# A change to a kernel

A Trainium2 kernel in Tile. Each change is traced through the code before it is run; then its result is given, and at the end why.

## The inputs

From the reference program:

~~~python
kernel_name = 'mk_gnn_preln_d4_gnn_r16_3c1c4b'
~~~

The reference program's inputs, by name, type and shape:

~~~text
x: float32 [3125, 128]
src: int32 [100000]
dst: int32 [100000]
edge_type_16: int32 [100000]
edge_weight: float32 [100000]
L0_gnn_W1: float32 [128, 128]
L0_gnn_a_src1: float32 [4, 32]
L0_gnn_a_dst1: float32 [4, 32]
L0_gnn_b1: float32 [128]
L0_gnn_W2: float32 [128, 128]
L0_gnn_a_src2: float32 [4, 32]
L0_gnn_a_dst2: float32 [4, 32]
L0_gnn_b2: float32 [128]
L1_gnn_weights: float32 [4, 128, 128]
L2_gnn_Wself1: float32 [128, 128]
L2_gnn_Wneigh1: float32 [128, 128]
L2_gnn_b1: float32 [128]
L2_gnn_Wself2: float32 [128, 128]
L2_gnn_Wneigh2: float32 [128, 128]
L2_gnn_b2: float32 [128]
L2_gnn_Wself3: float32 [128, 128]
L2_gnn_Wneigh3: float32 [128, 128]
L2_gnn_b3: float32 [128]
L2_gnn_Wskip1: float32 [128, 128]
L2_gnn_Wskip2: float32 [128, 128]
L2_gnn_g1: float32 [128]
L2_gnn_beta1: float32 [128]
L2_gnn_g2: float32 [128]
L2_gnn_beta2: float32 [128]
L2_gnn_g3: float32 [128]
L2_gnn_beta3: float32 [128]
L2_gnn_a1: float32 []
L2_gnn_a2: float32 []
L2_gnn_a3: float32 []
L3_gnn_edge_emb_W: float32 [16, 32]
L3_gnn_msg_W: float32 [128, 160]
L3_gnn_msg_b: float32 [128]
L3_gnn_upd_W: float32 [128, 128]
L3_gnn_upd_b: float32 [128]
L3_gnn_ln_g: float32 [128]
L3_gnn_ln_b: float32 [128]
~~~

## The kernel

This version passes the check below. Parts that the changes do not touch are left out, as marked.

~~~python
from contextlib import ExitStack
import concourse.bass as bass
import concourse.tile as tile
from concourse import mybir
from concourse._compat import with_exitstack
F32 = mybir.dt.float32
BF16 = mybir.dt.bfloat16
I32 = mybir.dt.int32
U8 = mybir.dt.uint8
FP8 = mybir.dt.float8e4
AF = mybir.ActivationFunctionType
OP = mybir.AluOpType
AX = mybir.AxisListType
PSUM = bass.MemoryType.PSUM
DRAM = bass.MemoryType.DRAM
P = 128
N = 3125
NB = 25
NP = NB * P
TAIL = N - (NB - 1) * P
D = 128
E = 100000
ROWS = -(-E // P)
EP = ROWS * P
NT = 16
ET = 32
HEADS = 4
# ... lines 28 to 35 left out
GB = 5
# ... lines 37 to 40 left out
CAP = [8, 4, 3, 3] + 15 * [2] + 6 * [1]
N_SLOTS = [NB * c + NB * c % 2 for c in CAP]
BASE = [sum(N_SLOTS[:d]) * P for d in range(NB + 1)]
TABLE = BASE[NB] + 9 * NB * P
EC = 896
EPART = -(-E // EC)
EK = EC // P
ENDS = [min(ROWS, int((E * min(1.0, (d + 1) * P / N) ** 0.5 + 720) / P) + 1) for d in range(NB)]
LOW = [0] + [max(0, int((E * (d * P / N) ** 0.5 - 720) / P)) for d in range(1, NB)]
WIDE = 4
FIELDS = 8
ROOM = 32
FIRST = 5
# ... lines 54 to 60 stand in the diff
def row_bcast(ap, width):
    return bass.AP(tensor=ap.tensor, offset=ap.offset, ap=[[0, P], [1, width]])
class Gnn:
    def __init__(self, ctx, tc, a, out):
        self.tc, self.nc, self.a, self.out = tc, tc.nc, a, out
        self.const = ctx.enter_context(tc.tile_pool(name="const", bufs=1))
        self.fence = {}
        self.dram = ctx.enter_context(tc.tile_pool(name="dram", bufs=1, space=DRAM))
    def constants(self):
        nc, k = self.nc, self.const
        jp = k.tile([P, P], I32, name="jp")
        nc.gpsimd.iota(jp, pattern=[[1, P]], base=0, channel_multiplier=-1)
        self.ident = k.tile([P, P], F32, name="ident")
        nc.vector.tensor_scalar(self.ident, jp, 0.0, None, op0=OP.is_equal)
        self.ident16 = k.tile([P, P], BF16, name="ident16")
        nc.vector.tensor_copy(self.ident16, self.ident)
        self.after = k.tile([P, P], F32, name="after")
        nc.vector.tensor_scalar(self.after, jp, 0.0, None, op0=OP.is_gt)
        self.ones = k.tile([P, P], F32, name="ones")
        nc.vector.memset(self.ones, 1.0)
        self.lane = k.tile([P, P], F32, name="lane")
        nc.gpsimd.iota(self.lane, pattern=[[1, P]], base=0, channel_multiplier=0,
                       allow_small_or_imprecise_dtypes=True)
        self.part = k.tile([P, 1], F32, name="part")
        nc.gpsimd.iota(self.part, pattern=[[1, 1]], base=0, channel_multiplier=1,
                       allow_small_or_imprecise_dtypes=True)
        self.real = k.tile([P, 1], F32, name="real")
        nc.vector.tensor_scalar(self.real, self.part, float(TAIL), None, op0=OP.is_lt)
# ... lines 89 to 95 left out
    def clear_tail(self):
        last = self.x[:, NB - 1, :]
        self.nc.vector.tensor_scalar(last, last, self.real, None, op0=OP.mult)
    def to_block(self, pool, out, value):
        nc = self.nc
        whole = pool.tile(list(value.shape), I32, name="whole")
        nc.vector.tensor_copy(whole, value)
        nc.vector.tensor_scalar(whole, whole, 7, None, op0=OP.arith_shift_right)
        nc.vector.tensor_copy(out, whole)
    def scatter_sorted(self, work, psum, rec, key, nb, dst):
# ... lines 106 to 108 left out
        for b in range(nb):
            nc.vector.tensor_scalar(mask[b % 2], key, float(b), None, op0=OP.is_equal, op1=OP.add,
                                    accum_out=tot[:, b : b + 1])
# ... lines 112 to 114 left out
        both = work.tile([P, 2, nb], F32, name="both")
        nc.vector.tensor_copy(both, pre)
        upto = work.tile([P, nb], F32, name="upto")
        nc.vector.tensor_tensor_scan(upto, self.ones[:, :nb], both[:, 1, :], 0.0, op0=OP.mult, op1=OP.add)
        first = work.tile([P, nb], F32, name="first")
        nc.vector.tensor_sub(first, upto, both[:, 1, :])
        nc.vector.scalar_tensor_tensor(first, first, -1.0, both[:, 0, :], op0=OP.add, op1=OP.add)
        pos = work.tile([P, ROWS], F32, name="pos")
        nc.vector.memset(pos, 0.0)
        for b in range(nb):
            m = mask[b % 2]
            nc.vector.tensor_scalar(m, key, float(b), None, op0=OP.is_equal)
# ... lines 127 to 129 left out
            nc.vector.copy_predicated(pos, m.bitcast(I32), rank)
        idx = work.tile([P, ROWS], I32, name="idx")
        nc.vector.tensor_copy(idx, pos)
        self.scatter(dst, [(idx[:, c : c + 1], rec[:, c, :]) for c in range(ROWS)])
    def wait_for(self, ins, other):
        self.tc.add_manual_dep(ins, other.name,
                               mybir.DependencyInfo(mybir.DependencyClass.Sync, mybir.DependencyReason.DATA),
                               reason="rows are in place")
    def read(self, dma, table):
        self.wait_for(dma.ins, self.fence[table.tensor.name])
    def scatter(self, dst, parts, **bounds):
        nc, tc = self.nc, self.tc
        key = dst.tensor.name
        done = []
        for idx, rows in parts:
            st = nc.gpsimd.indirect_dma_start(
                out=dst, out_offset=bass.IndirectOffsetOnAxis(ap=idx, axis=0), in_=rows, in_offset=None, **bounds)
            tc.declare_no_dep(st.ins, group=key, reason="each row has a place of its own")
            tc.add_to_no_dep_group(key, st.ins)
# ... lines 149 to 153 left out
        self.fence[key] = fence.ins
    def sort_edges(self):
        nc, tc, a = self.nc, self.tc, self.a
        self.sorted = self.dram.tile([EP, 4], F32, name="sorted")
        halfway = self.dram.tile([EP, 4], F32, name="halfway")
        counts = self.dram.tile([NB, NB], F32, name="counts")
        with ExitStack() as s:
            work = s.enter_context(tc.tile_pool(name="sort", bufs=1))
            hot = s.enter_context(tc.tile_pool(name="hot", bufs=2))
            psum = s.enter_context(tc.tile_pool(name="sort_ps", bufs=1, space=PSUM))
            rec = work.tile([P, ROWS, 4], F32, name="rec")
            whole = E // ROWS
            rest = E - whole * ROWS
            key_s = work.tile([P, ROWS], F32, name="key_s")
            key_d = work.tile([P, ROWS], F32, name="key_d")
            for f, (name, dt, fill) in enumerate((("src", I32, 0), ("dst", I32, NP),
                                                  ("edge_type_16", I32, 0), ("edge_weight", F32, 0.0))):
                raw = work.tile([P, ROWS], dt, name="raw_" + name)
                nc.vector.memset(raw[:, rest:], fill)
                v = a[name]
                n16 = whole // 16 * 16
                for p0, p1 in ((0, n16), (n16, whole)):
# ... lines 176 to 182 left out
            per = 46
            pairs = psum.tile([NB, NB], F32, name="pairs")
            for c0 in range(0, ROWS, per):
                n = min(per, ROWS - c0)
                oh = [hot.tile([P, per, NB], BF16, name=f"oh{i}") for i in range(2)]
# ... lines 188 to 203 left out
    def slots(self, pool, work, psum, count, nb, n_slots, extra):
# ... lines 205 to 225 left out
        last = work.tile([P, nb], F32, name="last")
# ... lines 227 to 237 left out
        junk = work.tile([P, nb], F32, name="junk")
        for g in range(groups):
            at = slice(g, g + 1)
            nc.vector.tensor_scalar(junk, s_end, slot[:, at], None, op0=OP.is_le, op1=OP.add,
                                    accum_out=bucket[:, at])
# ... lines 243 to 255 left out
        ps = psum.tile([P, P], F32, name="spread_ps")
# ... lines 257 to 259 left out
        ps = psum.tile([P, P], F32, name="spread_ps")
        self.nc.tensor.transpose(ps, block, self.ident)
        self.nc.scalar.copy(out, ps)
    def slot_records(self, hot, row, g):
        r = hot.tile([P, P * 4], F32, name="records")
        self.read(self.nc.gpsimd.indirect_dma_start(
            out=r, out_offset=None, in_=self.sorted.rearrange("(r e) f -> r (e f)", e=P),
            in_offset=bass.IndirectOffsetOnAxis(ap=row[:, g : g + 1], axis=0)), self.sorted)
        return r.rearrange("p (e f) -> p e f", f=4)
    def plan_slots(self):
# ... lines 270 to 273 left out
        self.w_of = k.tile([P, g1 * P], F32, name="w_of")
# ... lines 275 to 281 left out
        with ExitStack() as s:
            work = s.enter_context(tc.tile_pool(name="plan", bufs=1))
            hot = s.enter_context(tc.tile_pool(name="plan2", bufs=2))
            psum = s.enter_context(tc.tile_pool(name="plan_ps", bufs=4, space=PSUM))
            db = work.tile([P, NB, NB], F32, name="db")
# ... lines 287 to 315 left out
        with ExitStack() as s:
            work = s.enter_context(tc.tile_pool(name="plan3", bufs=1))
            hot = s.enter_context(tc.tile_pool(name="plan4", bufs=2))
# ... lines 319 to 321 left out
            db = work.tile([P, NB], F32, name="db3")
# ... lines 323 to 340 left out
    def build_graph(self):
        nc, tc = self.nc, self.tc
        self.graph = self.dram.tile([NP * NB, 2 * P], F32, name="graph")
        per = 8
        with ExitStack() as s:
            hot = s.enter_context(tc.tile_pool(name="build", bufs=3))
# ... lines 347 to 350 left out
            def parts(prev):
                for k0 in range(0, SLOTS, per):
                    oh_s = hot.tile([P, per, P], F32, name="oh_s")
                    nc.vector.tensor_tensor(oh_s, bc(self.src_of[:, k0 : k0 + per, None], [P, per, P]),
                                            bc(self.lane[:, None, :], [P, per, P]), op=OP.is_equal)
                    oh_d = hot.tile([P, per, P], F32, name="oh_d")
                    nc.vector.tensor_tensor(oh_d, bc(self.dst_of[:, k0 : k0 + per, None], [P, per, P]),
                                            bc(self.lane[:, None, :], [P, per, P]), op=OP.is_equal)
                    oh_w = hot.tile([P, per, P], F32, name="oh_w")
# ... lines 360 to 364 left out
                            ps = psum.tile([P, 2, 2 * P], F32, name="ps")
# ... lines 366 to 374 left out
        one, row = 2 * P, NB * 2 * P
# ... lines 376 to 406 left out
    def copy(self, i, out, in_):
        if i % 2:
            self.nc.vector.tensor_copy(out, in_)
        else:
            self.nc.scalar.copy(out, in_)
# ... lines 412 to 442 left out
        ps = psum.tile([P, len(CH), 512], F32, name="ps_sum")
# ... lines 444 to 451 left out
    def survey_graph(self):
# ... lines 453 to 456 left out
        with ExitStack() as s:
            one = s.enter_context(tc.tile_pool(name="survey", bufs=1))
            stream = s.enter_context(tc.tile_pool(name="survey_g", bufs=3))
# ... lines 460 to 488 left out
    def attention(self, x, out, suffix):
        nc, tc = self.nc, self.tc
        G = NB * HEADS
        with ExitStack() as s:
# ... lines 493 to 497 left out
            bias = self.load(one, f"L0_gnn_b{suffix}", [P, 1], lambda v: v[:, None])
# ... lines 499 to 513 left out
            with ExitStack() as s2:
                tmp = s2.enter_context(tc.tile_pool(name="gat_max", bufs=1))
                stream = s2.enter_context(tc.tile_pool(name="gat_linked", bufs=3))
                psum = s2.enter_context(tc.tile_pool(name="gat_max_ps", bufs=3, space=PSUM))
                least = tmp.tile([P, HEADS], F32, name="least")
                rows = [tmp.tile([P, NP], F32, name=f"rows{i}") for i in range(HEADS)]
# ... lines 520 to 524 left out
                for b in range(NB):
                    m = stream.tile([P, NP], U8, name="m8")
                    nc.sync.dma_start(m, self.linked[b])
                    for i in range(HEADS):
                        junk = stream.tile([P, NP], BF16, name="junk", bufs=2)
                        nc.vector.tensor_tensor_reduce(junk, m, rows[i], 1.0, 0.0, op0=OP.mult, op1=OP.max,
                                                       accum_out=most[:, b, i : i + 1])
# ... lines 532 to 541 left out
            with ExitStack() as s2:
                tmp = s2.enter_context(tc.tile_pool(name="gat_w", bufs=1))
                stream = s2.enter_context(tc.tile_pool(name="gat_g", bufs=3))
# ... lines 545 to 590 left out
    def layer1(self):
        nc, tc = self.nc, self.tc
        with ExitStack() as s:
            one = s.enter_context(tc.tile_pool(name="l1", bufs=1))
            stream = s.enter_context(tc.tile_pool(name="l1_g", bufs=3))
# ... lines 596 to 616 left out
            for k in range(1, KL):
# ... lines 618 to 621 left out
                nc.vector.scalar_tensor_tensor(square, new, 1.0, v[k - 1], op0=OP.mult, op1=OP.mult,
                                               accum_out=alpha)
# ... lines 624 to 639 left out
    def layer2(self):
        nc, tc = self.nc, self.tc
        with ExitStack() as s:
            one = s.enter_context(tc.tile_pool(name="l2", bufs=1))
            stream = s.enter_context(tc.tile_pool(name="l2_g", bufs=3))
# ... lines 645 to 652 left out
            def sage(out, yT, i):
                wts = [self.load(one, f"L2_gnn_{m}{i}", [D, D]) for m in ("Wself", "Wneigh")]
                bias, gain, shift = (self.load_row(one, f"L2_gnn_{m}{i}") for m in ("b", "g", "beta"))
# ... lines 656 to 687 left out
    def layer3(self):
        nc, tc = self.nc, self.tc
        table = self.dram.tile([NB, P, NT, D], F32, name="messages")
        sums = self.dram.tile([SLOTS3, P, D], F32, name="sums")
        per = 8
        with ExitStack() as s:
# ... lines 694 to 698 left out
            with ExitStack() as s2:
                tmp = s2.enter_context(tc.tile_pool(name="l3_w", bufs=1))
                rows = s2.enter_context(tc.tile_pool(name="l3_rows", bufs=3))
# ... lines 702 to 711 left out
                for out, w, n, m in ((msgT, msg[:, :D], D, D), (updT, upd, D, D), (typeT, msg[:, D:], ET, D),
                                     (embT, emb, ET, NT)):
                    ps = psum.tile([P, 4, P], F32, name="ps4")
                    nc.tensor.transpose(ps[:n, 0, :m], w, self.ident[:m, :m])
# ... lines 716 to 723 left out
                def keep(q, n, ps):
                    for j in range(n):
                        r = rows.tile([P, NT, D], F32, name="r")
                        nc.vector.tensor_tensor(r, of_type, bc(ps[:, j, None, :], [P, NT, D]), op=OP.add)
                        nc.scalar.activation(r, r, AF.Relu)
                        nc.sync.dma_start(table[q + j], r)
                self.project(psum, [(hT, msgT)], keep)
            with ExitStack() as s2:
                hot = s2.enter_context(tc.tile_pool(name="l3_hot", bufs=3))
# ... lines 733 to 736 left out
                for k0 in range(0, SLOTS3, per):
                    oh = hot.tile([P, per, P], F32, name="oh3")
                    nc.vector.tensor_tensor(oh, bc(self.dst3_of[:, k0 : k0 + per, None], [P, per, P]),
                                            bc(self.lane[:, None, :], [P, per, P]), op=OP.is_equal)
                    m = hot.tile([P, per, D], F32, name="m3")
                    acc = acc_pool.tile([P, per, D], F32, name="acc3")
                    for j in range(per):
                        k = k0 + j
                        nc.gpsimd.indirect_dma_start(
                            out=m[:, j, :], out_offset=None, in_=table.rearrange("b p t f -> (b p t) f"),
                            in_offset=bass.IndirectOffsetOnAxis(ap=self.from3_of[:, k : k + 1], axis=0))
                        if j % 4 == 0:
                            ps = psum.tile([P, 4, D], F32, name="ps3")
                        nc.tensor.matmul(ps[:, j % 4, :], lhsT=oh[:, j, :], rhs=m[:, j, :], start=True, stop=True)
# ... lines 751 to 753 left out
                    nc.sync.dma_start(sums[k0 : k0 + per].rearrange("k p f -> p k f"), acc)
            with ExitStack() as s2:
# ... lines 756 to 758 left out
                for b in range(NB):
                    nc.gpsimd.indirect_dma_start(
                        out=agg[:, b, :], out_offset=None, in_=sums.rearrange("k p f -> (k p) f"),
                        in_offset=bass.IndirectOffsetOnAxis(ap=self.last3[:, b : b + 1], axis=0))
# ... lines 763 to 776 left out
class FastGnn(Gnn):
    def constants(self):
# ... lines 779 to 782 left out
        self.wide_dl = self.const.tile([P, sum(N_SLOTS[:WIDE])], BF16, name="wide_dl")
    def load_x(self):
        pass
    def split3(self, out, of, rest, engine=None):
        nc = self.nc
        engine = engine or nc.gpsimd
        hi, mid, lo = out
        nc.scalar.copy(hi, of)
        engine.tensor_tensor(rest, of, hi, op=OP.subtract)
        nc.scalar.copy(mid, rest)
        engine.tensor_tensor(lo, rest, mid, op=OP.subtract)
    def place_edges(self, placed):
        nc, tc, a = self.nc, self.tc, self.a
        self.table = self.dram.tile([TABLE, ROOM], BF16, name="table")
        self.types = self.dram.tile([1, EPART * EC], BF16, name="types")
        self.src_of = self.dram.tile([P, EPART, EK], I32, name="src_of")
        self.dst_of = self.dram.tile([P, EPART, EK], F32, name="dst_of")
        n_pair = (NB + 1) // 2
        A = EPART
        with ExitStack() as s:
            work = s.enter_context(tc.tile_pool(name="place", bufs=1))
            hot = s.enter_context(tc.tile_pool(name="place_hot", bufs=3))
            psum = s.enter_context(tc.tile_pool(name="place_ps", bufs=1, space=PSUM))
# ... lines 806 to 811 stand in the diff
            raw = {}
            loads = (("dst", I32, NP, 0, nc.sync), ("src", I32, 0, 0, nc.scalar), ("edge_weight", F32, 0.0, 0, nc.sync),
                     ("edge_type_16", I32, 0, 0, nc.scalar), ("dst_next", I32, NP, 1, nc.sync))
            for name, dt, fill, skip, queue in loads:
                raw[name] = t = tile("raw_" + name, dt)
                nc.gpsimd.memset(t[:, rest - skip :], fill)
                v = a[name[:3] if skip else name]
                queue.dma_start(t[:whole, :], v[skip : skip + whole * EC].rearrange("(p c) -> p c", c=EC))
                queue.dma_start(t[whole:, : rest - skip], v[whole * EC + skip :][None, :])
            nc.gpsimd.memset(rec, 0.0)
            per = BASE[NB] // P
            none = work.tile([P, 14 * ROOM], BF16, name="none")
            nc.gpsimd.memset(none, -1.0)
            nc.sync.dma_start(self.table[: BASE[NB]].rearrange("(p i r) f -> p i (r f)", p=P, r=14),
                              bc(none[:, None, :], [P, per // 14, 14 * ROOM]))
            number = tile("number")
            nc.gpsimd.iota(number, pattern=[[1, EC]], base=0, channel_multiplier=EC, allow_small_or_imprecise_dtypes=True)
            V = nc.vector
            whole_of = lambda name, of, op, n: V.tensor_scalar(name, of, n, None, op0=op)
            db_i, sb_i, pair_i = tile("db_i", I32), tile("sb_i", I32), tile("pair_i", I32)
            whole_of(db_i, raw["dst"], OP.arith_shift_right, 7)
            whole_of(sb_i, raw["src"], OP.arith_shift_right, 7)
            whole_of(pair_i, raw["src"], OP.arith_shift_right, 8)
            odd_i = tile("odd_i", I32)
            whole_of(odd_i, sb_i, OP.bitwise_and, 1)
            db, sb, pair, unit = tile("db"), tile("sb"), tile("pair"), tile("unit")
            V.tensor_copy(db, db_i)
            V.tensor_copy(pair, pair_i)
# ... lines 840 to 842 left out
            V.tensor_tensor(same[:, 1:], db[:, 1:], db[:, : EC - 1], op=OP.is_equal)
            ending = tile("ending")
            V.tensor_scalar(ending, db, db[:, EC - 1 :], None, op0=OP.is_equal)
            V.scalar_tensor_tensor(ending, pair, 1.0, ending, op0=OP.add, op1=OP.mult)
            tail = work.tile([A, n_pair], F32, name="tail")
            for b in range(n_pair):
                junk = hot.tile([A, EC], F32, name="mask")
                V.scalar_tensor_tensor(junk, ending, float(b + 1), unit, op0=OP.is_equal, op1=OP.mult,
                                       accum_out=tail[:, b : b + 1])
            row = psum.tile([P, P], F32, name="ps_small")
            nc.tensor.transpose(row[:, :A], bc(db[:, :1], [A, P]), self.ident[:A, :A])
            before = work.tile([A, A], F32, name="before")
            V.scalar_tensor_tensor(before, row[:A, :A], db[:, EC - 1 :], self.after[:A, :A], op0=OP.is_equal, op1=OP.mult)
            ps = psum.tile([P, P], F32, name="ps_small")
            nc.tensor.matmul(ps[:A, :n_pair], lhsT=before, rhs=tail, start=True, stop=True)
            carry = work.tile([A, n_pair], F32, name="carry")
            V.tensor_copy(carry, ps[:A, :n_pair])
            nc.scalar.copy(sb, sb_i)
            cap, base, step = tile("cap"), tile("base"), tile("step")
            V.tensor_scalar(cap, db, 24.0, 8.0, op0=OP.is_gt, op1=OP.mult)
            V.tensor_scalar(cap, cap, 1.0, None, op0=OP.add)
            V.tensor_scalar(base, db, float(N_SLOTS[-1]), None, op0=OP.mult)
            for d in range(NB - 1):
                for _ in range(CAP[d] - CAP[d + 1]):
                    V.scalar_tensor_tensor(cap, db, d + 0.5, cap, op0=OP.is_lt, op1=OP.add)
                more = N_SLOTS[d] - N_SLOTS[d + 1]
                if more:
                    V.tensor_scalar(step, db, d + 1.0, float(more), op0=OP.min, op1=OP.mult)
# ... lines 871 to 873 left out
            left, wrong = tile("left"), work.tile([A, 2], F32, name="wrong")
            d0, d1 = tile("d0"), tile("d1")
            nc.scalar.copy(d0, raw["dst"])
            nc.scalar.copy(d1, raw["dst_next"])
            V.scalar_tensor_tensor(left, d0, 0.0, d1, op0=OP.add, op1=OP.is_gt, accum_out=wrong[:, :1])
            rank = tile("rank")
            V.memset(rank, 1.0)
            for b in range(n_pair):
                mask = hot.tile([A, EC], F32, name="mask")
                V.scalar_tensor_tensor(mask, pair, float(b), unit, op0=OP.is_equal, op1=OP.mult)
                run = hot.tile([A, EC], F32, name="run")
                V.tensor_tensor_scan(run, same, mask, carry[:, b : b + 1], op0=OP.mult, op1=OP.add)
                V.copy_predicated(rank, mask.bitcast(I32), run)
            r_i, hi_i = tile("r_i", I32), tile("hi_i", I32)
# ... lines 888 to 896 left out
            lane, level = tile("lane_f"), tile("level_f")
            V.tensor_copy(lane, r_i)
            V.tensor_copy(level, hi_i)
            V.tensor_add(level, level, base)
            V.scalar_tensor_tensor(lane, level, float(P), lane, op0=OP.mult, op1=OP.add)
            V.tensor_scalar(lane, lane, float(TABLE - 1), 0.0, op0=OP.min, op1=OP.max)
            V.scalar_tensor_tensor(left, cap, -float(P), r, op0=OP.mult, op1=OP.add)
            V.tensor_scalar(left, left, 0.0, None, op0=OP.is_ge, op1=OP.add, accum_out=wrong[:, 1:])
            ps = psum.tile([P, P], F32, name="ps_small")
            nc.tensor.matmul(ps[:, :2], lhsT=self.ones[:A], rhs=wrong, start=True, stop=True)
            V.tensor_reduce(self.bad[:, 2:3], ps[:, :2], axis=AX.X, op=OP.add)
            V.copy_predicated(lane, bc(self.bad[:A, 2:3].bitcast(I32), [A, EC]), number)
            idx = placed.tile([P, EK, A], I32, name="idx")
            for q, n in ((0, 4), (4, EK - 4)):
                ps = psum2.tile([P, 4, A], F32, name="ps_idx")
                for j in range(n):
# ... lines 913 to 922 stand in the diff
                nc.scalar.copy(t, of_i)
                fields.append((f, t))
            t_type = tile("field_type", BF16)
            nc.scalar.copy(t_type, raw["edge_type_16"])
            fields.append((TYPE, t_type))
            for f, t in fields:
                ps = psum2.tile([P, EK, A], BF16, name="ps_rec")
                for j in range(EK):
                    nc.tensor.transpose(ps[:, j, :], t[:, j * P : (j + 1) * P], self.ident16[:A, :A])
                nc.scalar.copy(rec_of[:, :, :, f], ps)
            key = self.table.tensor.name
            self.placed = {}
            for c in ORDER:
                p, k = divmod(c, EK)
                st = nc.gpsimd.indirect_dma_start(
                    out=self.table, out_offset=bass.IndirectOffsetOnAxis(ap=idx[:, k, p : p + 1], axis=0),
                    in_=rec[:, (k * A + p) * FIELDS :][:, :ROOM], in_offset=None)
                tc.declare_no_dep(st.ins, group=key, reason="each row has a place of its own")
                tc.add_to_no_dep_group(key, st.ins)
                self.placed[c] = st.ins
            sums = work.tile([A, NB], F32, name="sums")
            for d in range(NB):
                V.tensor_scalar(left, db, d + 0.5, None, op0=OP.is_lt, op1=OP.add, accum_out=sums[:, d : d + 1])
            ps = psum.tile([P, P], F32, name="ps_small")
            nc.tensor.matmul(ps[:, :NB], lhsT=self.ones[:A], rhs=sums, start=True, stop=True)
            upto = work.tile([P, NB], F32, name="upto")
            V.tensor_copy(upto, ps[:, :NB])
            beyond = work.tile([P, 2, NB], F32, name="beyond")
            V.memset(beyond, 0.0)
            for d in range(NB):
# ... lines 953 to 958 left out
            nc.scalar.copy(s0, raw["src"])
            for to, dt, of in ((self.src_of, I32, s0), (self.dst_of, F32, d0)):
                out = work.tile([P, A, EK], dt, name="in_order")
                for q, n in ((0, 4), (4, EK - 4)):
                    ps = psum2.tile([P, 4, A], F32, name="ps_idx")
                    for j in range(n):
                        nc.tensor.transpose(ps[:, j, :], of[:, (q + j) * P : (q + j + 1) * P], self.ident[:A, :A])
                    nc.scalar.copy(out.rearrange("p a k -> p k a")[:, q : q + n], ps[:, :n])
                nc.sync.dma_start(to, out)
    def open_build(self, s, counts):
        nc, tc = self.nc, self.tc
        self.counts = counts.tile([P, NB, NP], FP8, name="counts8")
        self.weights = self.dram.tile([NB, P, NP], F32, name="weights")
        self.wide = self.dram.tile([2, sum(N_SLOTS[:WIDE]) * P], BF16, name="wide")
        one = self.b_one = s.enter_context(tc.tile_pool(name="build", bufs=1))
        self.b_slots = s.enter_context(tc.tile_pool(name="build_s", bufs=1))
        self.b_hot = s.enter_context(tc.tile_pool(name="build_hot", bufs=2))
        self.b_out = s.enter_context(tc.tile_pool(name="build_out", bufs=3))
        self.b_ps = s.enter_context(tc.tile_pool(name="build_ps", bufs=2, space=PSUM))
        self.b_keys = s.enter_context(tc.tile_pool(name="build_keys", bufs=1, space=PSUM))
        self.lane16 = one.tile([P, P, 2], BF16, name="lane16")
# ... lines 980 to 987 stand in the diff
        cap = CAP[db]
        n_slots = N_SLOTS[db]
# ... lines 990 to 996 stand in the diff
            ld = nc.sync.dma_start(r[:rows], self.table[BASE[db] + a * rows * P :][: rows * P].rearrange(
                "(s e) f -> s e f", e=P))
# ... lines 999 to 1006 stand in the diff
                    nc.scalar.copy(rowed[:rows, i], r[:rows, :, f])
                    nc.scalar.dma_start(self.wide[i, (at + a * rows) * P : (at + (a + 1) * rows) * P].rearrange(
                        "(s e) -> s e", e=P), rowed[:rows, i])
        if db < WIDE:
            nc.scalar.copy(self.wide_dl[:, at : at + n_slots], keys[:, DL, :n_slots])
        for x0 in range(0, n_slots, BATCH):
# ... lines 1013 to 1025 stand in the diff
                    break
                i, j = divmod(sb, 2)
                if j == c == 0:
                    ps = self.b_ps.tile([P, 2, 2, P], F32, name="ps_cw")
                if c == 0 and sb % 4 == 0:
                    w_out = self.b_out.tile([P, 4, P], F32, name="w_out")
                of = (slice(None), x // 2, slice(None), x % 2)
# ... lines 1033 to 1041 stand in the diff
                    nc.scalar.copy(w_out[:, q % 4 : q % 4 + n], ps[:, 1, :n])
                    if sb % 4 == 3 or sb == NB - 1:
# ... lines 1044 to 1051 stand in the diff
        nc, V = self.nc, self.nc.vector
        each = lambda v: bc(v[:, :n, None], [P, n, D])
        mean = pool.tile([P, GB], F32, name="mean")
        V.tensor_reduce(mean[:, :n], x, axis=AX.X, op=OP.add)
        V.tensor_scalar(mean[:, :n], mean[:, :n], 1.0 / D, None, op0=OP.mult)
        V.tensor_tensor(y, x, each(mean), op=OP.subtract)
        square = pool.tile([P, GB, D], F32, name="square")[:, :n]
        nc.scalar.activation(square, y, AF.Square)
        rstd = pool.tile([P, GB], F32, name="rstd")
        V.tensor_reduce(rstd[:, :n], square, axis=AX.X, op=OP.add)
# ... lines 1062 to 1064 left out
        V.tensor_tensor(y, y, each(rstd), op=OP.mult)
    def open_attention(self, one):
# ... lines 1067 to 1069 left out
        self.parts = one.tile([P, NB, HEADS, 3, F2], BF16, name="parts")
        self.wx = [one.tile([D, D + 2 * HEADS], F32, name=f"wx{i}") for i in range(2)]
        self.gat_bias = [self.load_row(one, f"L0_gnn_b{i + 1}") for i in range(2)]
    def attention_weights(self, tmp, suffix):
# ... lines 1074 to 1076 left out
        nc.scalar.copy(wx[:, :D], w)
        prod = tmp.tile([P, HEADS, HC], F32, name="prod")
        for i, name in enumerate(("src", "dst")):
# ... lines 1080 to 1082 left out
    def project_nodes(self, tmp, psum, suffix, g):
        nc = self.nc
        yT = tmp.tile([P, GB, P], F32, name="gat_xT")
        for q, n in ((0, 4), (4, 1)):
            ps = psum.tile([P, 4, P], F32, name="ps4")
            for j in range(n):
                nc.tensor.transpose(ps[:, j, :], self.x[:, g * GB + q + j, :], self.ident)
            nc.scalar.copy(yT[:, q : q + n], ps[:, :n])
        for q, n in ((0, 3), (3, 2)):
# ... lines 1092 to 1096 left out
            nc.scalar.copy(self.x[:, b : b + n], ps[:, :n, :D])
    def attention_factors(self, tmp, psum, suffix):
# ... lines 1099 to 1105 left out
        ps = psum.tile([P, 4, P], F32, name="ps4")[:, 0]
        nc.tensor.transpose(ps[: 2 * HEADS], ends.rearrange("p i h -> p (i h)"), self.ident)
        ends_of = tmp.tile([2 * HEADS, 1], F32, name="ends_of")
        nc.vector.tensor_reduce(ends_of, ps[: 2 * HEADS], axis=AX.X, op=OP.max)
        ps = psum.tile([P, 4, P], F32, name="ps4")[:, 0]
        nc.tensor.matmul(ps[:, : 2 * HEADS], lhsT=bc(ends_of, [2 * HEADS, P]),
                         rhs=self.ident[: 2 * HEADS, : 2 * HEADS], start=True, stop=True)
        nc.vector.tensor_copy(ends, ps[:, : 2 * HEADS])
        at = slice(suffix * HEADS, (suffix + 1) * HEADS)
# ... lines 1115 to 1132 left out
    def source_parts(self, tmp, g):
        nc = self.nc
        at = slice(g * GB, (g + 1) * GB)
        heads = lambda v: v.rearrange("p b (h c) -> p b h c", h=HEADS)
        r = tmp.tile([P, GB, HEADS, F2], F32, name="r")
        for i in range(2):
# ... lines 1139 to 1142 left out
            nc.scalar.copy(r[:, :, :, lo + HC], f)
        rest = tmp.tile([P, GB, HEADS, F2], F32, name="rest")
        self.split3([self.parts[:, at, :, i] for i in range(3)], r, rest, nc.vector)
    def attend(self, suffix, a, b, pools):
        nc = self.nc
        V = nc.vector
        stream, done, u_tile, acc_tile, row_of, most = pools
        n = b - a
        at, cols = slice(a, b), slice(a * P, b * P)
        parts, minus = self.parts, self.gat_small[3]
        u = done.tile([P, most, HEADS, F1], F32, name="u")[:, :n]
        acc = done.tile([P, most, HEADS, F2], F32, name="acc")[:, :n]
        for q in range(n):
            wide = u_tile()
            for sb in range(NB):
                nc.tensor.matmul(wide[:, : HEADS * 3 * F1], lhsT=self.counts[:, sb, (a + q) * P : (a + q + 1) * P],
                                 rhs=parts[:, sb, :, :, F1:], start=(sb == 0), stop=(sb == NB - 1))
            V.tensor_reduce(u[:, q], wide[:, : HEADS * 3 * F1].rearrange("p (h s f) -> p h f s", h=HEADS, s=3),
                            axis=AX.X, op=OP.add)
        for i in range(HEADS):
            row = row_of(lambda j: bc(self.sd[:, a + j, 1, i : i + 1], [P, P]), n)
            ps = acc_tile()
            for sb in range(NB):
                over = stream.tile([P, most * P], BF16, name="over")
                V.scalar_tensor_tensor(over[:, : n * P], row, minus[:, sb, i : i + 1], self.counts[:, sb, cols],
# ... lines 1168 to 1175 left out
        of = lambda i, m: bc(factor[:, at, i, :, None], [P, n, HEADS, m])
        V.tensor_tensor(u, u, acc[:, :, :, F1:], op=OP.subtract)
        V.tensor_tensor(u, u, of(3, F1), op=OP.mult)
        first = acc[:, :, :, :F1]
        V.tensor_tensor(first, first, of(2, F1), op=OP.mult)
        V.tensor_tensor(u, u, first, op=OP.add)
        V.tensor_tensor(first[:, :, :, :HC], heads(y), of(4, HC), op=OP.mult)
        nc.scalar.copy(first[:, :, :, HC], factor[:, at, 4])
        V.tensor_tensor(u, u, first, op=OP.add)
# ... lines 1185 to 1190 left out
    def graph_and_layer0(self, counts):
        nc, tc = self.nc, self.tc
        with ExitStack() as s:
            one = s.enter_context(tc.tile_pool(name="l0", bufs=1))
            self.open_attention(one)
            with ExitStack() as s2:
                tmp = s2.enter_context(tc.tile_pool(name="gat_h", bufs=1))
                two = s2.enter_context(tc.tile_pool(name="gat_r", bufs=2))
# ... lines 1199 to 1210 left out
            with ExitStack() as s2:
                stream = s2.enter_context(tc.tile_pool(name="gat_c", bufs=4))
# ... lines 1213 to 1230 left out
                with ExitStack() as s3:
                    tmp = s3.enter_context(tc.tile_pool(name="gat_h", bufs=1))
                    two = s3.enter_context(tc.tile_pool(name="gat_r", bufs=2))
# ... lines 1234 to 1239 left out
            with ExitStack() as s2:
                before = s2.enter_context(tc.tile_pool(name="l0_x", bufs=1))
                stream = s2.enter_context(tc.tile_pool(name="gat_c", bufs=8))
                rows = s2.enter_context(tc.tile_pool(name="gat_d", bufs=2))
# ... lines 1244 to 1246 left out
                x0 = before.tile([P, NB, D], F32, name="x0")
# ... lines 1248 to 1267 left out
    def layer1(self):
        nc, tc = self.nc, self.tc
        with ExitStack() as s:
# ... lines 1271 to 1292 left out
            stream = s.enter_context(tc.tile_pool(name="l1_g", bufs=3))
            for k in range(1, KL):
# ... lines 1295 to 1299 left out
                nc.vector.scalar_tensor_tensor(square, new, 1.0, v[k - 1], op0=OP.mult, op1=OP.mult,
                                               accum_out=alpha)
# ... lines 1302 to 1317 left out
    def layer2(self):
        nc, tc = self.nc, self.tc
        last = 3 * D
        with ExitStack() as s:
# ... lines 1322 to 1327 left out
            parts = one.tile([P, NB, last + 1], BF16, name="l2_parts")
# ... lines 1329 to 1331 left out
            rows = {}
# ... lines 1333 to 1340 left out
            def prepare(g, i):
# ... lines 1342 to 1364 left out
                rest = tmp.tile([P, GB, D], F32, name="rest")
                self.split3([parts[:, at, k * D : (k + 1) * D] for k in range(3)], z, rest)
            def finish(g, i):
                at = slice(g * GB, (g + 1) * GB)
                t = own[:, at]
                wide = lambda row: bc(row[:, None, :], [P, GB, D])
# ... lines 1371 to 1419 left out
    def layer3(self):
        nc, tc = self.nc, self.tc
        V = nc.vector
        pre = self.dram.tile([NP, D], F32, name="pre")
        PIECE = 16
        with ExitStack() as s:
# ... lines 1426 to 1441 left out
            with ExitStack() as s2:
                tmp = s2.enter_context(tc.tile_pool(name="l3_w", bufs=1))
                two = s2.enter_context(tc.tile_pool(name="l3_two", bufs=2))
# ... lines 1445 to 1464 left out
                whole, rest = (tmp.tile([3 * ET, D], F32, name=m) for m in ("whole_t", "rest_t"))
                V.tensor_tensor(whole, ps[: 3 * ET, 0, :], msg_b[: 3 * ET], op=OP.add)
                parts = [tmp.tile([3 * ET, D], BF16, name=f"type_part{i}") for i in range(3)]
# ... lines 1468 to 1470 left out
                for g in range(GN):
# ... lines 1472 to 1486 left out
                    rest = two.tile([P, GB, D], F32, name="rest")
# ... lines 1488 to 1490 left out
            hot = s.enter_context(tc.tile_pool(name="l3_hot", bufs=3))
            line = s.enter_context(tc.tile_pool(name="l3_line", bufs=2))
            psum = s.enter_context(tc.tile_pool(name="l3_ps2", bufs=2, space=PSUM))
            ps_one = s.enter_context(tc.tile_pool(name="l3_ps1", bufs=1, space=PSUM))
            keys = ps_one.tile([P, 512], F32, name="keys")
# ... lines 1496 to 1504 left out
            def leave(a, b):
# ... lines 1506 to 1511 left out
                whole = min(b, NB - 1)
# ... lines 1513 to 1522 left out
            def products():
                for d in range(WIDE):
                    at = sum(N_SLOTS[:d])
                    n_slots = CAP[d] * NB
                    of = keys[:, 200 * (d % 2) :][:, :n_slots]
                    nc.scalar.copy(of, self.wide_dl[:, at : at + n_slots])
                    agg = ps_one.tile([P, D], F32, name="agg_wide")
                    for x0 in range(0, n_slots, PIECE):
# ... lines 1531 to 1538 left out
                        for y0 in range(0, n, 4):
                            k = min(4, n - y0)
                            oh = hot.tile([P, 4, P], F32, name="oh_wide")
# ... lines 1542 to 1557 left out
            def fetches():
                agg, of = {}, {}
                left = list(range(WIDE, NB))
                gone = WIDE
                for c0 in range(LOW[WIDE], ROWS, PIECE):
                    n = min(PIECE, ROWS - c0)
                    typ = type_hot(self.types[:, c0 * P : (c0 + n) * P], n)
                    for y0 in range(0, n, 4):
# ... lines 1566 to 1568 left out
                        for j in range(k):
                            nc.gpsimd.indirect_dma_start(
                                out=m[:, j, :], out_offset=None, in_=pre,
                                in_offset=bass.IndirectOffsetOnAxis(ap=src_of[:, a + j : a + j + 1], axis=0))
# ... lines 1573 to 1608 left out
        whole = pool.tile([1, 1], I32, name="whole")
# ... lines 1610 to 1612 left out
            one = pool.tile([1, 1], F32, name="one")
            nc.vector.tensor_scalar(one, ps[:1], 0.5, None, op0=OP.is_gt)
            nc.vector.tensor_copy(whole, one)
        return nc.values_load(whole, min_val=0, max_val=1)
# ... lines 1617 to 1623 left out
            with tc.tile_pool(name="placed", bufs=1) as placed:
                g.place_edges(placed)
                counts = keep.enter_context(tc.tile_pool(name="counts", bufs=1, side="right"))
# ... lines 1627 to 1635 left out
            with tc.tile_pool(name="slots", bufs=1) as g.slot_pool:
# ... lines 1637 to 1674 left out
~~~

## The check

Each version is built for the chip and then run in the instruction-level simulator with its race detector on. The run must end, and the outputs must be finite and agree with the reference within bounds. A version can fail by a data race, a semaphore race, a deadlock, NaN or inf, wrong values, a read of memory that it has not written, or a refusal by the build. The simulator fills memory that was never written with NaN and refuses most reads of bytes that still belong to an earlier tile. Tile gives a tile its slot at its first write; tiles of one tag take their slots in the order in which the code first writes them, while other ready work may be reordered; a deadlock over slots is found when the kernel is built.

## Change 1, to the kernel above

~~~diff
--- before.py
+++ after.py
@@ -54,7 +54,7 @@
 ORDER = list(range(LOW[FIRST], ROWS)) + list(range(LOW[FIRST]))
 GROUPS = [(q, q + 4) for q in range(FIRST, NB, 4)] + [(0, 3), (3, 5)]
 BATCH = 8
-SL, DL, WT, TYPE = 0, 1, 2, 5
+SL, DL, WT, TYPE = 0, 1, 2, 4
 CB = [(q, min(4, NB - q)) for q in range(0, NB, 4)]
 def bc(ap, shape):
     return ap.to_broadcast(shape)
@@ -806,6 +806,7 @@
             psum2 = s.enter_context(tc.tile_pool(name="place_ps2", bufs=2, space=PSUM))
             tile = lambda name, dt=F32: work.tile([A, EC], dt, name=name)
             rec = placed.tile([P, EK * A * FIELDS + ROOM - FIELDS], BF16, name="rec")
+            rec_w = rec[:, : EK * A * FIELDS].bitcast(F32).rearrange("p (k a f) -> p k a f", k=EK, f=FIELDS // 2)
             rec_of = rec[:, : EK * A * FIELDS].rearrange("p (k a f) -> p k a f", k=EK, f=FIELDS)
             whole = E // EC
             rest = E - whole * EC
@@ -913,10 +914,13 @@
                     nc.tensor.transpose(ps[:, j, :], lane[:, (q + j) * P : (q + j + 1) * P], self.ident[:A, :A])
                 V.tensor_copy(idx[:, q : q + n], ps[:, :n])
             w = raw["edge_weight"]
-            parts = [tile(f"w16_{i}", BF16) for i in range(3)]
-            self.split3(parts, w, tile("rest"), V)
+            for q, n in ((0, 4), (4, EK - 4)):
+                ps = psum2.tile([P, 4, A], F32, name="ps_idx")
+                for j in range(n):
+                    nc.tensor.transpose(ps[:, j, :], w[:, (q + j) * P : (q + j + 1) * P], self.ident[:A, :A])
+                nc.scalar.copy(rec_w[:, q : q + n, :, WT // 2], ps[:, :n])
             of_i = tile("of_i", I32)
-            fields = [(WT + i, p) for i, p in enumerate(parts)]
+            fields = []
             for f, name in ((SL, "src"), (DL, "dst")):
                 t = tile(f"field{f}", BF16)
                 whole_of(of_i, raw[name], OP.bitwise_and, 127)
@@ -980,8 +984,8 @@
         nc.vector.tensor_copy(self.lane16, bc(self.lane[:, :, None], [P, P, 2]))
         self.minus_most = one.tile([P, 1], F32, name="minus_most")
         nc.vector.memset(self.minus_most, -MOST)
-        self.above = one.tile([P, NB], F32, name="above")
-        self.junk = one.tile([P, NB, P], FP8, name="junk")
+        self.above = one.tile([P, NB * 5], F32, name="above")
+        self.junk = one.tile([P, 5, P], FP8, name="junk")
     def build_block(self, db):
         nc, tc = self.nc, self.tc
         lane = self.lane16
@@ -990,7 +994,9 @@
         halves = -(-n_slots // P)
         rows = n_slots // halves
         need = [self.placed[c] for c in range(LOW[db], ENDS[db])]
-        keys = self.b_keys.tile([P, WT + 3, N_SLOTS[0]], BF16, name="keys")
+        both = self.b_keys.tile([P, 2, N_SLOTS[0]], F32, name="keys")
+        keys = both[:, 0].bitcast(BF16).rearrange("p (f x) -> p f x", f=2)
+        w_of = both[:, 1]
         at = sum(N_SLOTS[:db])
         for a in range(halves):
             r = self.b_slots.tile([P, P, ROOM], BF16, name="slots")
@@ -999,8 +1005,11 @@
             for ins in need:
                 self.wait_for(ld.ins, ins)
             tc.declare_no_dep(ld.ins, group=self.table.tensor.name, keep=need, reason="its edges are in these")
-            for f in range(WT + 3):
-                nc.tensor.transpose(keys[:, f, a * rows : (a + 1) * rows], r[:rows, :, f], self.ident16[:rows, :rows])
+            part = slice(a * rows, (a + 1) * rows)
+            for f in (SL, DL):
+                nc.tensor.transpose(keys[:, f, part], r[:rows, :, f], self.ident16[:rows, :rows])
+            nc.tensor.transpose(w_of[:, part], r.rearrange("p e f -> p (e f)").bitcast(F32).rearrange(
+                "p (e f) -> p e f", f=ROOM // 2)[:rows, :, WT // 2], self.ident[:rows, :rows])
             if db < WIDE:
                 rowed = self.b_one.tile([P, 2, P], BF16, name="rowed")
                 for i, f in enumerate((SL, TYPE)):
@@ -1013,13 +1022,14 @@
             k = min(BATCH, n_slots - x0)
             h = k // 2
             wide = [P, h, P, 2]
-            key = lambda f: bc(keys[:, f, x0 : x0 + 2 * h].rearrange("p (a b) -> p a b", b=2)[:, :, None, :], wide)
+            key = lambda v: bc(v[:, x0 : x0 + 2 * h].rearrange("p (a b) -> p a b", b=2)[:, :, None, :], wide)
             oh_s, oh_d = (self.b_hot.tile([P, BATCH // 2, P, 2], BF16, name=m) for m in ("oh_s", "oh_d"))
-            oh_w = self.b_hot.tile([P, 3, BATCH // 2, P, 2], BF16, name="oh_w")
+            oh_w, oh_d32 = (self.b_hot.tile([P, BATCH, P], F32, name=m) for m in ("oh_w", "oh_d32"))
+            paired = lambda t: t.rearrange("p (a b) n -> p a n b", b=2)[:, :h]
             for oh, f in ((oh_s, SL), (oh_d, DL)):
-                nc.vector.tensor_tensor(oh[:, :h], bc(lane[:, None], wide), key(f), op=OP.is_equal)
-            for t in range(3):
-                nc.vector.tensor_tensor(oh_w[:, t, :h], oh_s[:, :h], key(WT + t), op=OP.mult)
+                nc.vector.tensor_tensor(oh[:, :h], bc(lane[:, None], wide), key(keys[:, f]), op=OP.is_equal)
+            nc.vector.tensor_tensor(paired(oh_w), oh_s[:, :h], key(w_of), op=OP.mult)
+            nc.scalar.copy(paired(oh_d32), oh_d[:, :h])
             for x in range(k):
                 sb, c = divmod(x0 + x, cap)
                 if sb == NB:
@@ -1033,9 +1043,8 @@
                 last = c == cap - 1
                 nc.tensor.matmul(ps[:, 0, j, :], lhsT=oh_s[of], rhs=oh_d[of], start=(j == c == 0), stop=last,
                                  skip_group_check=True)
-                for t in range(3):
-                    nc.tensor.matmul(ps[:, 1, j, :], lhsT=oh_d[of], rhs=oh_w[:, t][of], start=False,
-                                     stop=(last and t == 2), skip_group_check=True)
+                nc.tensor.matmul(ps[:, 1, j, :], lhsT=oh_d32[:, x, :], rhs=oh_w[:, x, :], start=False, stop=last,
+                                 skip_group_check=True)
                 if last and (j == 1 or sb == NB - 1):
                     q, n = 2 * i, j + 1
                     nc.scalar.copy(self.counts[:, q : q + n, db * P : (db + 1) * P], ps[:, 0, :n], saturate=True)
@@ -1044,8 +1053,9 @@
                         b = sb // 4 * 4
                         nc.scalar.dma_start(self.weights[db, :, b * P : (sb + 1) * P].rearrange("p (b s) -> p b s", s=P),
                                             w_out[:, : sb + 1 - b])
-        nc.scalar.activation(self.junk, self.counts[:, :, db * P : (db + 1) * P], AF.Relu, bias=self.minus_most,
-                             accum_out=self.above[:, db : db + 1], saturate=False)
+        for q in range(0, NB, 5):
+            nc.scalar.activation(self.junk, self.counts[:, q : q + 5, db * P : (db + 1) * P], AF.Relu, bias=self.minus_most,
+                                 accum_out=self.above[:, db * 5 + q // 5 : db * 5 + q // 5 + 1], saturate=False)
     def load_graph(self, dst, b, weights=False):
         self.nc.sync.dma_start(dst.rearrange("p b s -> p (b s)"), self.weights[b])
     def normal(self, pool, y, x, n):
~~~

### Trace

1. Hunks in order.
 - `TYPE` goes from 5 to 4.
 - `rec_w` is an F32 view of `rec`.
 - The `split3` of the edge weight goes. Seven fp32 transposes through tag `ps_idx` come in, followed by ACT copies into `rec_w`.
 - `above` becomes 125 columns and `junk` becomes `[P, 5, P]`.
 - `keys` (five bf16 planes in PSUM) becomes `both`, `[P, 2, 200]` F32, with a bf16 view and the plane `w_of`.
 - The weight planes' transposes become one fp32 transpose.
 - `oh_w` becomes F32, `oh_d32` is new, and three bf16 matmuls become one fp32 matmul.
 - The count check becomes five activations.

2. Record layout. `EC` = 896, `EPART` = 112, `EK` = 7. `rec` is 7·112·8 + 24 = 6296 bf16, or 12592 bytes, a multiple of 4. The sliced part is 6272 bf16 = 3136 words = 7·112·4. `WT // 2` = 1, so a weight fills bytes 4 to 7 of its 16-byte record, bf16 fields 2 and 3. `SL` is 0, `DL` is 1 and `TYPE` is 4, so nothing overlaps. Fields 5 to 7 stay zero from `nc.gpsimd.memset(rec, 0.0)`.

3. Does every record get its weight?
 - Trip `(0, 4)`: j = 0..3 reads `w[:, 0:512]`, and `ps[:, :4]` is copied to `rec_w[:, 0:4, :, 1]`, shape `[128, 4, 112]` on both sides.
 - Trip `(4, 3)`: columns 512 to 895 go to k = 4..6. The unfilled fourth plane of `ps` is not read.
 - `w` has 112 partitions and the identity is `[:A, :A]`. Row 111 is loaded for 544 columns, and the rest holds the fill 0.0.
 - The tile is 4·112·4 = 1792 bytes, within a bank, under the same tag and shape as before.
 - This ACT copy reads fp32 PSUM and writes SBUF, which is legal. The scatter reads `rec` afterwards. Tile tracks the tile behind the view, so the scatter waits for the copy.

4. Do raw fp32 halves carried as bf16 cause harm? The scatter and the load of `r` are bf16-to-bf16 DMAs, so no cast applies and the bits move intact. About one low half in 256 would look like a bf16 NaN or inf if its bits are uniform. Which engine instructions read field 2 or 3 as bf16? The transposes take `for f in (SL, DL)`, and `rowed` takes `(SL, TYPE)`, so none does. Whether the simulator objects to such a pattern inside a DMA is not shown and the Trainium skill does not say. This remains a risk.

5. Reading the table. `r` is `[P, 128, 32]` bf16, or 4096 per partition. As F32 that is 2048 = 128·16. Index 1 gives bytes 4 to 7 of each 64-byte row, the same place as in step 2. Empty slots hold bf16 -1.0 twice, an fp32 of about -1.002, which is finite. The transposed input is `[rows, 128]` with a step of 16 words and the identity is F32 `[rows, rows]`. The output is `[128, rows]` F32. Shapes and dtypes agree.

6. PSUM plane `both`: 2·200·4 = 1600 bytes, one bank. The bf16 view of plane 0 is 400 elements = 2·200.
 - Slot counts by cap: 8 gives 200 in two halves of 100; 4 gives 100; 3 gives 76; 2 gives 50; 1 gives 26.
 - The Trainium skill's PSUM page says a 2-byte transpose writes word pairs. Every run is even. The starts are 0, 200, 400 and 600 bytes, all multiples of 4, so no neighbour is damaged.
 - Plane 1 starts at byte 800, and `w_of[:, 100:200]` starts at 1200.
 - Do later transposes clear bits needed in this bank? Nothing accumulates there, and only bits are cleared, not data.
 - The old planes' readers are gone. `keys[:, DL, :n_slots]` still names plane 1 of the bf16 view.

7. One-hots. For db = 0, x0 = 0: k = 8, h = 4, wide `[128, 4, 128, 2]`. `paired(oh_w)` maps slot 2a+b to `[a, n, b]`, so `oh_w[:, x, :]` equals the former `[x // 2, :, x % 2]`.
 - For 50 slots the last batch is x0 = 48, k = 2, h = 1, writing slots 0 and 1. For 26 it is x0 = 24, k = 2. For 76 it is x0 = 72, k = 4. k is always even, so each slot read was written.
 - The padding slot of 26 or 76 stops at `if sb == NB`.
 - The multiply has one SBUF and one PSUM input, and writes F32 to SBUF. That is legal under the one-PSUM-input rule, with three free dims. An empty slot has an `oh_s` of zero, so the product is -0.0.
 - ACT copies `oh_d` to F32 exactly.

8. Accumulation. `ps` is `[P, 2, 2, P]` F32 = 2048 bytes, one bank.
 - j = c = 0: the count matmul with start clears the bank's bits. The weight matmul with `start=False` finds clear bits and overwrites plane 1, j = 0.
 - c = 1: bits are set, so it adds.
 - j = 1, c = 0: both matmuls find their own columns clear and overwrite.
 - sb = 24: i = 12, j = 0, so a fresh tile and one column block, copied out as n = 1.
 - Both weight operands are F32, and output `[dst, src]` keeps its orientation. The former bf16 split summed to the same weight, so values agree to fp32 rounding.

9. Slots and waits. `oh_w` and `oh_d32` are two tags with two buffers each, first written after `oh_s` and `oh_d` in each batch and released by that batch's matmuls. The ACT copy waits only on the DVE compare, and `counts` and `w_out` copies wait on earlier or current matmuls. No cycle forms.

10. The overflow check. q = 0, 5, 10, 15, 20 writes columns db·5 + 0..4, so db = 0 fills 0..4 and db = 24 fills 120..124. All 125 are written if every block is built. Repeated writes of `junk` stay on ACT and nothing reads it. The reader of `above` is left out. A reduction of the whole tile fits any width, but that cannot be confirmed.

11. Space. `build_hot` grows by (8192 − 6144)·2 = 4096 bytes, `junk` shrinks by 2560 and `above` grows by 400. The net is about +1,900 bytes per partition. The full total depends on omitted pools, so it cannot be formed. In `place` the removed tiles free 3·1792 + 3584 = 8960 bytes.

12. Weighing. Layout, parity, bank bits and slot mapping all close. The riskiest new access is the F32 read of `r` at `WT // 2`, closed by the matching write to `rec_w[:, q : q + n, :, WT // 2]`. Residual risks are bf16-typed DMAs carrying NaN-like halves, the unseen reader of `above`, and about 1,900 bytes of space. The forecast is that it will pass.

Verdict before the run: it passes the check (chance of passing: 77 in 100).

### Result

The version produced NaN or inf.

~~~text
NonfiniteError: rec_103 has 1 nan elements, 0.0244140625%
~~~

## Trying a fix

Step 4 found it: the message's percentage makes one NaN in 4096 elements, which is the scatter's 128 by `ROOM` slice of `rec`, read as BF16. An fp32 weight's low half forms the NaN. Table fill, scatter and load need F32 views, whose words are finite.

~~~diff
--- before.py
+++ after.py
@@ -794,5 +794,5 @@
     def place_edges(self, placed):
         nc, tc, a = self.nc, self.tc, self.a
-        self.table = self.dram.tile([TABLE, ROOM], BF16, name="table")
+        self.table = self.dram.tile([TABLE, ROOM // 2], F32, name="table")
         self.types = self.dram.tile([1, EPART * EC], BF16, name="types")
         self.src_of = self.dram.tile([P, EPART, EK], I32, name="src_of")
@@ -825,5 +825,5 @@
             nc.gpsimd.memset(none, -1.0)
             nc.sync.dma_start(self.table[: BASE[NB]].rearrange("(p i r) f -> p i (r f)", p=P, r=14),
-                              bc(none[:, None, :], [P, per // 14, 14 * ROOM]))
+                              bc(none[:, :].bitcast(F32)[:, None, :], [P, per // 14, 7 * ROOM]))
             number = tile("number")
             nc.gpsimd.iota(number, pattern=[[1, EC]], base=0, channel_multiplier=EC, allow_small_or_imprecise_dtypes=True)
@@ -941,5 +941,5 @@
                 st = nc.gpsimd.indirect_dma_start(
                     out=self.table, out_offset=bass.IndirectOffsetOnAxis(ap=idx[:, k, p : p + 1], axis=0),
-                    in_=rec[:, (k * A + p) * FIELDS :][:, :ROOM], in_offset=None)
+                    in_=rec[:, :].bitcast(F32)[:, (k * A + p) * FIELDS // 2 :][:, : ROOM // 2], in_offset=None)
                 tc.declare_no_dep(st.ins, group=key, reason="each row has a place of its own")
                 tc.add_to_no_dep_group(key, st.ins)
@@ -1001,5 +1001,6 @@
         for a in range(halves):
             r = self.b_slots.tile([P, P, ROOM], BF16, name="slots")
-            ld = nc.sync.dma_start(r[:rows], self.table[BASE[db] + a * rows * P :][: rows * P].rearrange(
+            r32 = r.rearrange("p e f -> p (e f)").bitcast(F32).rearrange("p (e f) -> p e f", f=ROOM // 2)
+            ld = nc.sync.dma_start(r32[:rows], self.table[BASE[db] + a * rows * P :][: rows * P].rearrange(
                 "(s e) f -> s e f", e=P))
             for ins in need:
@@ -1009,6 +1010,5 @@
             for f in (SL, DL):
                 nc.tensor.transpose(keys[:, f, part], r[:rows, :, f], self.ident16[:rows, :rows])
-            nc.tensor.transpose(w_of[:, part], r.rearrange("p e f -> p (e f)").bitcast(F32).rearrange(
-                "p (e f) -> p e f", f=ROOM // 2)[:rows, :, WT // 2], self.ident[:rows, :rows])
+            nc.tensor.transpose(w_of[:, part], r32[:rows, :, WT // 2], self.ident[:rows, :rows])
             if db < WIDE:
                 rowed = self.b_one.tile([P, 2, P], BF16, name="rowed")
~~~

As F32, a record's words are the source and destination lanes, the weight, the type over a zero half, and zero, all finite; the fill stays two bf16 -1.0 halves. Row bytes and offsets are unchanged, and no space is added. Some words are subnormal, which a same-dtype copy should keep. Left-out uses of `self.table`, the omitted reader of `above` and the roughly 1,900 extra bytes remain risks. A pass is likely. Chance of passing: 77 in 100.

The patched version passed the check.

The run confirms the cause and that the F32 fill, scatter and load pass together; no hunk was tested alone, and no chip run was made. The patch only quiets the check: the same bytes reach the same addresses as before. It keeps the whole change and adds no order, but a BF16 NaN in a low half, such as `SL` or `TYPE`, would now pass these DMAs unseen. In the type's word the type is the low half and the zero half is the high one, so the word is subnormal. The printed code shows no other place to mend.

## Why change 1 failed

The deciding rule is read from the message together with the passing run: finiteness is judged in the dtype of the view through which an operand is read, even for a move. As F32, a weight's two halves are judged as one finite word. In the passing kernel the same scatter was safe because `split3` stored three real BF16 parts.

On a chip only the checker's objection is absent: the DMA skill page ties a cast to differing dtypes, and here both are BF16, so the bits are copied. No chip run shows this.

The trace in hindsight. Step 4 reached the place and left it open: "Whether the simulator objects to such a pattern inside a DMA is not shown". Its search for bf16 reads of fields 2 and 3 covered only engine instructions, and step 12 then ranked the matter as residual. The check's list includes NaN, and the scatter declares a BF16 operand. Of 65536 patterns, 254 are BF16 NaNs. With four records on each of 128 partitions, one slice carries 512 weights, so about two NaNs under step 4's uniformity assumption, and 100000 edges make one nearly certain. On this point only the checker's attitude was uncertain, and that deserved far more weight than a pass at 77 allowed.

Step 5 has a false number: bf16 -1.0 twice is 0xBF80BF80, whose fraction is 49024 / 8388608, so about -1.0058, not -1.002. It is finite either way. Step 9 is wrong that the ACT copy "waits only on the DVE compare": with two buffers, the copy into `oh_d32` also waits for the earlier matmuls that last read its buffer. Those do not depend on this copy, so that wait closes no cycle. The slot counts of steps 6 and 7 and the net of about 1,900 bytes of step 11 hold. The patched version passed, so the risks left open in step 12, the unseen reader of `above` and the added space, did no harm in this check.

To carry over. When a change packs raw fp32 bits into a BF16 tile, check every instruction that names those bytes as BF16, DMAs included, and count how many halves have an all-ones exponent. Harmless moved bits can still fail a finiteness check.
